# A change to a kernel

A Trainium2 kernel in raw Bass. Each change is traced through the code before it is run; then its result is given, and at the end why.

## The inputs

From the reference program:

~~~python
kernel_name = 'mk_gnn_preln_d4_gnn_r8_eb46f0'
~~~

The reference program's inputs, by name, type and shape:

~~~text
x: float32 [12500, 32]
src: int32 [400000]
dst: int32 [400000]
edge_attr_10: float32 [400000, 10]
edge_attr_3: float32 [400000, 3]
edge_attr_32: float32 [400000, 32]
edge_attr_4: float32 [400000, 4]
edge_attr_8: float32 [400000, 8]
edge_weight: float32 [400000]
L0_gnn_eps: float32 [1]
L1_gnn_W1: float32 [10, 16]
L1_gnn_W2: float32 [16, 896]
L3_gnn_fc_w1: float32 [8, 256]
L3_gnn_fc_w2: float32 [256, 256]
~~~

## The kernel

This version passes the check below. Parts that the changes do not touch are left out, as marked.

~~~python
from contextlib import ExitStack
import concourse.bass as bass
from concourse import mybir
F32 = mybir.dt.float32
BF16 = mybir.dt.bfloat16
I32 = mybir.dt.int32
ALU = mybir.AluOpType
ACT = mybir.ActivationFunctionType
AX = mybir.AxisListType
N, D, E = 12500, 32, 400000
P = 128
T = 5
GE = P * T
G = E // GE
NP, NJ = 125, N // 125
EJ = E // NP
UNROLL = 4
PEEL = G - (G - 2 * UNROLL + 3) // UNROLL * UNROLL
TRASH = P
WIN = P
HI = (N + P - 1) // P
MUL1, OUT1, HID1, EMB1 = 16, 8, 16, 10
MUL3, HID3, EMB3 = 8, 256, 8
EPS = 1e-5
TANH_GAIN = 1.593
class Group:
    def __init__(self, base, i=None):
        self.base, self.i = base, i
    def slot(self, n):
        return self.base % n
    def times(self, per, more=0):
        at = per * self.base + more
        return at if self.i is None else self.i * (per * UNROLL) + at
    def turn(self, n):
        at = self.base // n
        return at if self.i is None else self.i * (UNROLL // n) + at
def wait_count(eng, sem, count):
    if isinstance(count, int) and count <= 0:
        return
    eng.wait_ge(sem, count)
# ... lines 41 to 47 left out
def spread(ap, shape, axis):
    return ap.unsqueeze(axis).to_broadcast(shape)
class Sems:
    def __init__(self, nc, prefix):
        self.nc, self.prefix, self.made = nc, prefix, {}
    def __call__(self, name):
        if name not in self.made:
            self.made[name] = self.nc.alloc_semaphore(f"{self.prefix}_{name}")
        return self.made[name]
    def clear(self):
        self.nc.clear_and_free_semaphores(list(self.made.values()))
        self.nc.all_engine_barrier()
def setup_pass(nc, a):
    with ExitStack() as ctx:
        sem = Sems(nc, "setup")
        sb = lambda name, shape, dt=F32: ctx.enter_context(nc.sbuf_tensor(name, shape, dt))
        zeros = sb("zeros", [P, NJ * D])
        vec = sb("vec", [NP, EJ * 3])
# ... lines 66 to 70 left out
        block = ctx.enter_context(nc.Block())
# ... lines 72 to 107 left out
        def _(act):
            act.wait_ge(lengths, 1)
            nc.scalar.activation(length[:], length[:], ACT.Sqrt).then_inc(roots, 1)
# ... lines 111 to 125 left out
        sem = Sems(nc, f"node{layer}")
        sb = lambda name, shape, dt=F32: ctx.enter_context(nc.sbuf_tensor(f"L{layer}_{name}", shape, dt))
        sums = a["sums_sb"]
        work = sb("work", [NP, NJ * D])
        stat = sb("stat", [NP, NJ])
        deg = sb("deg", [NP, NJ]) if layer == 2 else None
        eps = sb("eps", [NP, 1]) if layer == 1 else None
# ... lines 133 to 135 left out
        parts = sb("parts", [NP, NJ * D * 3], BF16) if layer in (1, 2) else None
        x, h, norm = a["x_sb"], a["h_sb"], a["norm_sb"]
        x3, h3, w3 = (z[:].rearrange("p (j d) -> p j d", d=D) for z in (x, h, work))
        block = ctx.enter_context(nc.Block())
        steps = [0]
        @block.sync
        def _(sp):
            if layer == 1:
                sp.dma_start(eps[:], a["eps"]).then_inc(eps_in, 16)
            if layer == 2:
                sp.dma_start(deg[:], a["deg"][0:N, :].rearrange("(p j) o -> p (j o)", p=NP)).then_inc(deg_in, 16)
        @block.scalar
        def _(act):
            if layer == 2:
                act.wait_ge(deg1_ready, 1)
                nc.scalar.activation(norm[:], norm[:], ACT.Sqrt).then_inc(degroot_ready, 1)
            if layer < 4:
                act.wait_ge(var_ready, 1)
                nc.scalar.activation(stat[:], stat[:], ACT.Sqrt).then_inc(root_ready, 1)
# ... lines 155 to 213 left out
def edge_pass(nc, a, layer):
# ... lines 215 to 220 left out
    LOADS = 16 * (3 + len(attrs) + bool(emb))
    GATHERED = 16 * T * len(gathers)
# ... lines 223 to 225 left out
        sem = a["sems"][layer]
        sb = lambda name, shape, dt=F32: ctx.enter_context(nc.sbuf_tensor(f"g{layer}_{name}", shape, dt))
        ps = lambda name, shape, dt=F32: ctx.enter_context(nc.psum_tensor(f"g{layer}_{name}", shape, dt))
        idx = {n: [sb(f"i_{n}{s}", [P, T], I32) for s in range(UNROLL)] for n in ("src", "dst")}
        row = [sb(f"row{s}", [P, T, P], I32) for s in range(UNROLL)]
        attr = {n: [sb(f"a_{n}{s}", [P, T, width[n]]) for s in range(UNROLL)] for n in attrs}
        embt = [sb(f"embt{s}", [emb, GE]) for s in range(UNROLL)] if emb else None
        got = {n: [sb(f"g_{n}{s}", [P, T, D]) for s in range(2)] for n in gathers}
        msg = [sb(f"msg{s}", [P, T, D]) for s in range(2)] if layer != 2 else got["dst"]
# ... lines 235 to 237 left out
        earlier = sb("earlier", [P, T, P])
        idxf = sb("idxf", [P, T])
        repeat = sb("repeat", [P, T])
        before = sb("before", [P, P])
# ... lines 242 to 244 left out
        gathered = [sem(f"gathered{s}") for s in range(2)]
        scattered = [sem(f"scattered{s}") for s in range(2)]
        v, load_used, got_used, same_ready, slot_ready, msg_ready, sum_ready, summed_ready, const, const2, weights_in, weights_ready = (
            sem(n) for n in ("v", "load_used", "got_used", "same_ready", "slot_ready", "msg_ready", "sum_ready", "summed_ready",
                             "const", "const2", "weights_in", "weights_ready"))
# ... lines 250 to 261 left out
            w1 = sb("w1", [EMB1, HID1])
            w2_in = sb("w2_in", [HID1, 7, MUL1, OUT1])
            w2 = sb("w2", [HID1, 1024])
            vec_w = sb("vec_w", [HID1, MUL1, OUT1])
            vec_w_ready = sem("vec_w_ready")
            ht = [sb(f"ht{s}", [HID1, GE]) for s in range(2)]
            u32 = sb("u32", [P, T, 32])
            v16 = sb("v16", [P, T, MUL1, 3])
            dots = sb("dots", [P, T, MUL1, 3])
            prod = sb("prod", [P, T, 24 * 32])
            prodv = sb("prodv", [P, T, 24 * 16])
            red = sb("red", [P, T, 24])
            redv = sb("redv", [P, T, 24])
            gate = [sb(f"gate{s}", [P, T, 16]) for s in range(2)]
            vout = sb("vout", [P, T, 8, 3])
# ... lines 277 to 280 left out
            w1 = sb("w1", [EMB3, HID3])
            w2_in = sb("w2_in", [P, 2, 4, MUL3, MUL3])
# ... lines 283 to 286 left out
            dots = sb("dots", [P, T, MUL3, 3])
            prods = sb("prods", [P, T, 128])
            prodt = sb("prodt", [P, T, 64])
            prodv = sb("prodv", [P, T * 3, 64])
            rt = sb("rt", [P, T, 8])
            rv = sb("rv", [P, T * 3, 8])
            vout = sb("vout", [P, T, 8, 3])
# ... lines 294 to 298 left out
        block = ctx.enter_context(nc.Block())
# ... lines 300 to 360 left out
            def step(g):
                gather(g)
                if g.base >= 2:
                    scatter(Group(g.base - 2, g.i))
# ... lines 365 to 420 left out
                    vec.tensor_single_scalar(bits[:, 0, :], idx["src"][s][:], P - 1, ALU.bitwise_and)
                    link(vec.tensor_single_scalar(bits[:, 1, :], idx["src"][s][:], 7, ALU.logical_shift_right))
# ... lines 423 to 427 left out
                    link(vec.tensor_add(got["src"][s2][:], got["src"][s2][:], attr["e32"][s][:]))
                    vec.tensor_scalar_max(msg[s2][:], got["src"][s2][:], 0.0).then_inc(msg_ready, 1)
# ... lines 430 to 604 left out
def pipeline(eng, body):
    def plain(step):
        return lambda k: Group(step - k) if 0 <= step - k < G else None
    for step in range(WARM):
        body(plain(step))
    with eng.Fori(0, (G - WARM) // UNROLL) as i:
        for c in range(UNROLL):
            body(lambda k, c=c: Group(WARM + c - k, i))
    for step in range(G, G + DEPTH):
        body(plain(step))
assert (G - WARM) % UNROLL == 0 and WARM > DEPTH + UNROLL
def done(eng, sem, g):
    eng.wait_ge(sem, g.times(1, 1))
def free(eng, sem, g, slots):
    wait_count(eng, sem, g.times(1, 1 - slots))
def arrived(eng, sems, g, adds):
    eng.wait_ge(sems[g.slot(len(sems))], g.turn(len(sems)) * adds + adds)
def fetched(eng, sems, g, adds, slots):
    n = len(sems)
    wait_count(eng, sems[g.slot(n)], g.turn(n) * adds - adds * (slots // n - 1))
def window_setup(nc, a):
    with ExitStack() as ctx:
        sem = Sems(nc, "win")
        sb = lambda name, shape, dt=F32: ctx.enter_context(nc.sbuf_tensor(f"win_{name}", shape, dt))
        GP = G // NP
        dst = sb("dst", [NP, GP, GE], I32)
# ... lines 631 to 634 left out
        negrel = sb("negrel", [NP, GP, GE])
# ... lines 636 to 639 left out
        block = ctx.enter_context(nc.Block())
        @block.sync
        def _(sp):
            sp.dma_start(dst[:].rearrange("p g e -> p (g e)"), a["dst"].rearrange("(p g) q t -> p (g q t)", p=NP)).then_inc(dst_in, 16)
            sp.dma_start(row[:].rearrange("p g e -> p (g e)"), a["dst_row"].rearrange("(p g) e -> p (g e)", p=NP)).then_inc(dst_in, 16)
            sp.wait_ge(v, 6)
            sp.dma_start(a["negrel"].rearrange("(p g) q t -> p (g q t)", p=NP), negrel[:].rearrange("p g e -> p (g e)")).then_inc(out, 16)
            sp.dma_start(a["rel_row"].rearrange("(p g) e -> p (g e)", p=NP), rel_row[:].rearrange("p g e -> p (g e)")).then_inc(out, 16)
            sp.dma_start(a["base"].rearrange("(p g) o -> p (g o)", p=NP), low_i[:]).then_inc(out, 16)
            sp.dma_start(a["span"].rearrange("(p g) o -> p (g o)", p=NP), high[:]).then_inc(out, 16)
            sp.wait_ge(out, 64)
            sp.dma_start(a["base_sb"][:], a["base"].rearrange("g o -> o g")).then_inc(back, 16)
# ... lines 652 to 655 left out
        def _(dve):
            vec = nc.vector
            dve.wait_ge(dst_in, 32)
            vec.tensor_reduce(low[:], dst[:], AX.X, ALU.min).then_inc(v, 1)
            vec.tensor_reduce(high[:], dst[:], AX.X, ALU.max).then_inc(v, 1)
            dve.wait_ge(v, 2)
            vec.tensor_copy(low_i[:], low[:]).then_inc(v, 1)
            vec.tensor_sub(high[:], high[:], low[:]).then_inc(v, 1)
            vec.tensor_tensor(negrel[:], spread(low[:], [NP, GP, GE], 2), dst[:], ALU.subtract).then_inc(v, 1)
            vec.tensor_tensor(rel_row[:], row[:], spread(low[:], [NP, GP, GE], 2), ALU.subtract).then_inc(v, 1)
            dve.wait_ge(back, 32)
            vec.tensor_reduce(widest[:], spans[:], AX.X, ALU.max).then_inc(v, 1)
            dve.wait_ge(v, 7)
            vec.tensor_single_scalar(a["flag_sb"][:], widest[:], float(WIN), ALU.is_lt).then_inc(flag_ready, 1)
    sem.clear()
def window_sums(nc, a, layer):
    with ExitStack() as ctx:
        sem = a["sems"][layer]
        p_all = ctx.enter_context(nc.psum_tensor(f"f{layer}_sums", [NP, NJ * D], F32))
        turned, copied = sem("turned"), sem("copied")
        block = ctx.enter_context(nc.Block())
        @block.tensor
        def _(pe):
            nodes = a["acc_t"][:, 0:N].rearrange("d (p j) -> d p j", j=NJ)
            for j in range(NJ):
                last = nc.tensor.matmul(p_all[:, j * D:(j + 1) * D], nodes[:, :, j], a["ident"][0:D, 0:D], start=True, stop=True)
            last.then_inc(turned, 1)
        @block.vector
        def _(dve):
            dve.wait_ge(turned, 1)
            nc.vector.tensor_copy(a["sums_sb"][:], p_all[:]).then_inc(copied, 1)
            dve.wait_ge(copied, 1)
def table_sums(nc, a, layer):
    with ExitStack() as ctx:
        sem = a["sems"][layer]
        parts = [a["sums_sb"]] + [ctx.enter_context(nc.sbuf_tensor(f"t{layer}_sums{t}", [NP, NJ * D], F32)) for t in range(1, T)]
        sums_in, summed = sem("sums_in"), sem("summed")
        block = ctx.enter_context(nc.Block())
        @block.sync
        def _(sp):
            for t in range(T):
                sp.dma_start(parts[t][:], a["acc"][layer][t][0:N, :].rearrange("(p j) d -> p (j d)", p=NP)).then_inc(sums_in, 16)
        @block.vector
        def _(dve):
            dve.wait_ge(sums_in, 16 * T)
            for t in range(1, T):
                nc.vector.tensor_add(parts[0][:], parts[0][:], parts[t][:]).then_inc(summed, 1)
                dve.wait_ge(summed, t)
def clear_tables(nc, a, layer):
    with ExitStack() as ctx:
        sem = a["sems"][layer]
        zeros = ctx.enter_context(nc.sbuf_tensor(f"z{layer}_zeros", [P, NJ * D], F32))
        zeroed, zero_out = sem("zeroed"), sem("zero_out")
        block = ctx.enter_context(nc.Block())
        @block.gpsimd
        def _(pool):
            pool.memset(zeros[:], 0.0).then_inc(zeroed, 1)
        @block.sync
        def _(sp):
            sp.wait_ge(zeroed, 1)
            for rows in a["acc"][layer]:
                sp.dma_start(rows[0:N, :].rearrange("(p r) d -> p (r d)", p=NP), zeros[0:NP, :]).then_inc(zero_out, 16)
# ... lines 718 to 728 stand in the diff
        dist = self.dist[g.slot(2)]
        free(act, self.hot_ready, g, 2)
        for t in range(T):
            last = self.nc.scalar.activation(dist[:, t, :], self.a["row_iota"][:], ACT.Abs, bias=negrel[:, t:t + 1])
        last.then_inc(self.dist_ready, 1)
        done(act, self.dist_ready, g)
        free(act, self.acc_ready, g, 2)
        self.nc.scalar.activation(self.hot[g.slot(2)][:], dist[:], ACT.Relu, scale=-1.0, bias=1.0).then_inc(self.hot_ready, 1)
    def sum_window(self, pe, g, msg, msg_ready):
        done(pe, self.hot_ready, g)
        done(pe, msg_ready, g)
# ... lines 740 to 753 stand in the diff
def window_pass_0(nc, a):
    LOADS, GATHERED = 16 * 3, 16 * T
    with ExitStack() as ctx:
        sem = a["sems"][0]
        sb, ps = tensors(nc, ctx, "w0")
        w = WindowPass(nc, a, 0, sb, ps)
        idx = [sb(f"idx{s}", [P, T], I32) for s in range(UNROLL)]
        edge = [sb(f"edge{s}", [P, T, D]) for s in range(UNROLL)]
        negrel = [sb(f"negrel{s}", [P, T]) for s in range(UNROLL)]
        rows = [sb(f"rows{s}", [P, T, D]) for s in range(2)]
        msg = [sb(f"msg{s}", [P, T, D]) for s in range(2)]
# ... lines 765 to 772 left out
        gathered = [sem(f"gathered{s}") for s in range(2)]
        bits_ready, bitf_ready, deg_hot_ready, added, msg_ready, zero_ready, deg_ready, deg_copied, deg_out = (
            sem(n) for n in ("bits_ready", "bitf_ready", "deg_hot_ready", "added", "msg_ready", "zero_ready",
                             "deg_ready", "deg_copied", "deg_out"))
        block = ctx.enter_context(nc.Block())
        @block.sync
        def _(sp):
            def step(at):
                if g := at(0):
                    s, k = g.slot(UNROLL), g.times(1)
                    fetched(sp, gathered, g, GATHERED, UNROLL)
                    sp.nop(nofuse=True)
                    free(sp, msg_ready, g, UNROLL)
                    free(sp, w.hot_ready, g, UNROLL)
                    sp.dma_start(idx[s][:], pick(a["src"], k)).then_inc(loaded[s], 16)
                    sp.dma_start(edge[s][:].rearrange("p t d -> p (t d)"), pick(a["e32"], k)).then_inc(loaded[s], 16)
                    sp.dma_start(negrel[s][:], pick(a["negrel"], k)).then_inc(loaded[s], 16)
# ... lines 790 to 794 left out
        def _(pool):
            pool.memset(no_hot[:], 0.0).then_inc(zero_ready, 1)
            def step(at):
                if g := at(0):
                    s2 = g.slot(2)
                    free(pool, msg_ready, g, 2)
                    pool.nop(nofuse=True)
                    arrived(pool, loaded, g, LOADS)
                    pool.nop(nofuse=True)
                    gather_rows(pool, a["table"][0], idx[g.slot(UNROLL)], rows[s2], gathered[s2])
            pipeline(pool, step)
        @block.vector
        def _(dve):
            vec = nc.vector
            def step(at):
# ... lines 810 to 832 left out
        def _(act):
            def step(at):
                if g := at(1):
                    arrived(act, loaded, g, LOADS)
                    w.one_hot(act, g, negrel[g.slot(UNROLL)])
            pipeline(act, step)
# ... lines 839 to 842 left out
            def step(at):
                if g := at(1):
                    s2 = g.slot(2)
                    done(pe, deg_hot_ready, g)
                    for t in range(T):
                        nc.tensor.matmul(p_deg[:], hot_hi[s2][:, t, :], hot_lo[s2][:, t, :], start=False, stop=False, skip_group_check=True)
                    w.sum_window(pe, g, msg[s2], msg_ready)
            pipeline(pe, step)
            nc.tensor.matmul(p_deg[:], no_hot[:, 0:HI], no_hot[:], start=False, stop=True, skip_group_check=True).then_inc(deg_ready, 1)
def gather_rows(pool, table, idx, rows, sem):
    for t in range(T):
        pool.indirect_dma_start(out=rows[:, t, :], out_offset=None, in_=table[0:N, :],
                                in_offset=bass.IndirectOffsetOnAxis(ap=idx[:, t:t + 1], axis=0)).then_inc(sem, 16)
def load_weights_3(nc, w2_in, w2):
    vec = nc.vector
# ... lines 858 to 863 left out
        last = vec.tensor_copy(w2[:, k, 192:256].rearrange("h (o u) -> h o u", u=8), r[3])
    return last
def window_pass_3(nc, a):
    LOADS, GATHERED = 16 * 4, 16 * T
    with ExitStack() as ctx:
        sem = a["sems"][3]
        sb, ps = tensors(nc, ctx, "w3")
        w = WindowPass(nc, a, 3, sb, ps)
        idx = [sb(f"idx{s}", [P, T], I32) for s in range(UNROLL)]
        harm = [sb(f"harm{s}", [P, T, 4]) for s in range(UNROLL)]
        embt = [sb(f"embt{s}", [EMB3, GE]) for s in range(UNROLL)]
        negrel = [sb(f"negrel{s}", [P, T]) for s in range(UNROLL)]
        rows = [sb(f"rows{s}", [P, T, D]) for s in range(2)]
        msg = [sb(f"msg{s}", [P, T, D]) for s in range(2)]
        w1 = sb("w1", [EMB3, HID3])
        w2_in = sb("w2_in", [P, 2, 4, MUL3, MUL3])
# ... lines 880 to 883 left out
        dots = sb("dots", [P, T, MUL3, 3])
        prods = sb("prods", [P, T, 128])
        prodt = sb("prodt", [P, T, 64])
        prodv = sb("prodv", [P, T * 3, 64])
        rt = sb("rt", [P, T, 8])
        rv = sb("rv", [P, T * 3, 8])
        vout = sb("vout", [P, T, 8, 3])
# ... lines 891 to 893 left out
        gathered = [sem(f"gathered{s}") for s in range(2)]
        dots_ready, x_ready, w_used, red_ready, vout_ready, msg_ready, h_mm, ht_ready, w_mm, weights_in, weights_ready = (
            sem(n) for n in ("dots_ready", "x_ready", "w_used", "red_ready", "vout_ready", "msg_ready", "h_mm", "ht_ready",
                             "w_mm", "weights_in", "weights_ready"))
        block = ctx.enter_context(nc.Block())
# ... lines 899 to 916 left out
        def _(pool):
            def step(at):
                if g := at(0):
                    s2 = g.slot(2)
                    free(pool, msg_ready, g, 2)
                    pool.nop(nofuse=True)
                    arrived(pool, loaded, g, LOADS)
                    pool.nop(nofuse=True)
                    gather_rows(pool, a["table"][3], idx[g.slot(UNROLL)], rows[s2], gathered[s2])
            pipeline(pool, step)
        @block.vector
        def _(dve):
# ... lines 929 to 931 left out
            def step(at):
                if g := at(1):
# ... lines 934 to 950 left out
                    for t in range(T):
                        last = vec.tensor_mul(prodv[:, 3 * t:3 * t + 3, :].rearrange("p k (w u) -> p k w u", u=8),
# ... lines 953 to 970 left out
        def _(act):
            def step(at):
                if g := at(1):
# ... lines 974 to 976 left out
                    for k in range(2):
                        last = nc.scalar.activation(ht[s2][:, k, :], p_h[k][:, 0:GE], ACT.Relu,
                                                    scale=0.5 / 16.0 * (1.0 / 128.0) ** 0.5 / (E / N) ** 0.5)
                    last.then_inc(ht_ready, 1)
# ... lines 981 to 984 left out
        def _(pe):
            pe.wait_ge(weights_ready, 1)
            def step(at):
                if g := at(1):
# ... lines 989 to 991 left out
                    for k in range(2):
                        for c0, c1 in ((0, 512), (512, GE)):
                            last = nc.tensor.matmul(p_h[k][:, c0:c1], w1[:, k * P:(k + 1) * P], embt[s][:, c0:c1], start=True, stop=True)
                    last.then_inc(h_mm, 1)
                if g := at(2):
                    w.sum_window(pe, g, msg[g.slot(2)], msg_ready)
                if g := at(1):
                    done(pe, ht_ready, g)
                    free(pe, w_used, g, 1)
                    for t in range(T):
                        for k in range(2):
                            last = nc.tensor.matmul(p_w[:, t * 256:(t + 1) * 256], ht[g.slot(2)][:, k, t * P:(t + 1) * P], w2[:, k, :],
                                                    start=k == 0, stop=k == 1)
                    last.then_inc(w_mm, 1)
            pipeline(pe, step)
class WindowGather:
    def __init__(self, nc, a, layer, sb, ps, p_rows=None):
        self.nc, self.a, self.layer, sem = nc, a, layer, a["sems"][layer]
# ... lines 1010 to 1016 stand in the diff
        sp.nop(nofuse=True)
        base = sp.value_load(self.a["base_sb"][0:1, bass.ds(k, 1)], min_val=0, max_val=N - 1)
        sp.dma_start(self.rel_row[s][:], self.a["rel_row"][bass.ds(k, 1), :].to_broadcast([P, GE])).then_inc(sem, 16)
        sp.dma_start(self.nodes[s][:], self.a["split"][self.layer][bass.ds(base, WIN), :]).then_inc(sem, 16)
    def one_hot(self, dve, g):
        free(dve, self.rows_ready, g, 2)
        self.nc.vector.tensor_scalar(self.hot[g.slot(2)][:], self.rel_row[g.slot(UNROLL)][:], self.a["col_iota"][:, 0:1], None,
                                     ALU.is_equal).then_inc(self.hot_ready, 1)
    def product(self, pe, g):
        done(pe, self.hot_ready, g)
        nodes = self.nodes[g.slot(UNROLL)]
        for t in range(T):
            for part in range(3):
# ... lines 1030 to 1035 stand in the diff
        sem = a["sems"][2]
        sb, ps = tensors(nc, ctx, "w2")
        w = WindowGather(nc, a, 2, sb, ps)
        idx = [sb(f"idx{s}", [P, T], I32) for s in range(UNROLL)]
        row = [sb(f"row{s}", [P, T, P], I32) for s in range(UNROLL)]
        msg = [sb(f"msg{s}", [P, T, D]) for s in range(2)]
        summed = [sb(f"summed{s}", [P, T, D]) for s in range(4)]
        slot_idx = [sb(f"slot_idx{s}", [P, T], I32) for s in range(4)]
        same = [sb(f"same{s}", [P, T, P]) for s in range(2)]
        earlier = sb("earlier", [P, T, P])
# ... lines 1046 to 1053 left out
        msg_ready, sum_ready, summed_ready = sem("msg_ready"), sem("sum_ready"), sem("summed_ready")
        block = ctx.enter_context(nc.Block())
        @block.sync
        def _(sp):
            def step(at):
                if g := at(0):
                    s, k = g.slot(UNROLL), g.times(1)
                    free(sp, same_ready, g, UNROLL)
                    free(sp, w.rows_ready, g, UNROLL)
                    w.load(sp, g, loaded[s])
                    sp.dma_start(idx[s][:], pick(a["src"], k)).then_inc(loaded[s], 16)
                    sp.dma_start(row[s][:].rearrange("p t q -> p (t q)"),
                                 a["src_row"][bass.ds(k, 1), :].to_broadcast([P, GE])).then_inc(loaded[s], 16)
            pipeline(sp, step)
        @block.gpsimd
        def _(pool):
            def step(at):
# ... lines 1071 to 1087 left out
        def _(dve):
            vec = nc.vector
            def step(at):
                if g := at(1):
# ... lines 1092 to 1098 left out
                    vec.tensor_tensor(same[s2][:], row[s][:], spread(idxf[:], [P, T, P], 2), ALU.is_equal).then_inc(same_ready, 1)
                    done(dve, same_ready, g)
                    vec.tensor_mul(earlier[:], same[s2][:], spread(a["before"][:], [P, T, P], 1)).then_inc(earlier_ready, 1)
                    vec.tensor_scalar(other[:], idxf[:], -1.0, a["trash"][:, 0:1], ALU.mult, ALU.add)
                    done(dve, earlier_ready, g)
                    vec.tensor_reduce(repeat[:], earlier[:], AX.X, ALU.add).then_inc(repeat_ready, 1)
# ... lines 1105 to 1113 left out
        def _(pe):
            def step(at):
# ... lines 1116 to 1119 left out
                if g := at(2):
# ... lines 1121 to 1123 left out
                    free(pe, summed_ready, g, 1)
                    pe.nop(nofuse=True)
                    for t in range(T):
                        last = nc.tensor.matmul(p_sum[:, t, :], same[s2][:, t, :], msg[s2][:, t, :], start=True, stop=True)
                    last.then_inc(sum_ready, 1)
            pipeline(pe, step)
        @block.scalar
        def _(act):
            def step(at):
# ... lines 1133 to 1139 stand in the diff
                    nc.scalar.copy(summed[g.slot(4)][:], p_sum[:]).then_inc(summed_ready, 1)
# ... lines 1141 to 1152 stand in the diff
        "deg": dram("deg", (HI * P, 1)),
    }
    a.update({
        "split": {layer: dram(f"split{layer}", (N + WIN, 3 * D), BF16) for layer in (1, 2)},
        "negrel": dram("negrel", (G, P, T)), "rel_row": dram("rel_row", (G, GE), BF16),
        "base": dram("base", (G, 1), I32), "span": dram("span", (G, 1)),
    })
    unit = dram("unit", (E, 3))
    a["unit"] = unit.rearrange("(p e) c -> p (e c)", p=NP)
    with ExitStack() as ctx:
        held = {
            "x_sb": ([NP, NJ * D], F32), "h_sb": ([NP, NJ * D], F32), "sums_sb": ([NP, NJ * D], F32), "norm_sb": ([NP, NJ], F32),
            "acc_t": ([D, N + WIN], F32), "base_sb": ([1, G], I32), "flag_sb": ([1, 1], I32),
            "row_iota": ([P, P], F32), "col_iota": ([P, 1], F32), "trash": ([P, 1], F32), "before": ([P, P], F32), "ident": ([P, P], F32),
        }
        for name, (shape, dt) in held.items():
            a[name] = ctx.enter_context(nc.sbuf_tensor(name, shape, dt))
        a["sems"] = [Sems(nc, f"edge{layer}") for layer in range(4)]
# ... lines 1171 to 1183 stand in the diff
                    clear_tables(nc, a, layer)
                edge_pass(nc, a, layer)
                if layer != 2:
                    table_sums(nc, a, layer)
            if layer == 2:
                table_sums(nc, a, layer)
            a["sems"][layer].clear()
        node_pass(nc, a, 4)
def kernel(x, src, dst, edge_attr_10, edge_attr_3, edge_attr_32, edge_attr_4, edge_attr_8, edge_weight,
# ... lines 1193 to 1199 left out
    arrays = {
# ... lines 1201 to 1203 left out
        "src_row": columns(src).reshape(G, GE),
        "dst_row": columns(dst).reshape(G, GE),
        "emb10": columns(edge_attr_10),
        "vec3": c(np.asarray(edge_attr_3).reshape(NP, EJ * 3)),
        "e32": c(np.asarray(edge_attr_32).reshape(G, P, T * 32)),
        "e4": c(np.asarray(edge_attr_4).reshape(G, P, T * 4)),
        "emb8": columns(edge_attr_8),
        "weight": c(np.asarray(edge_weight).reshape(G, P, T)),
# ... lines 1212 to 1217 stand in the diff
    nc = bacc.Bacc("TRN2", target_bir_lowering=False, num_devices=1)
    args = [nc.dram_tensor(name, z.shape, mybir.dt.from_np(z.dtype), kind="ExternalInput").ap() for name, z in arrays.items()]
    out = nc.dram_tensor("out", (NP, NJ * D), F32, kind="ExternalOutput").ap()
    build(nc, *args, out)
    r = run_bass_kernel_spmd(nc, [arrays], core_ids=[0])
    return r.results[0]["out"].reshape(N, D)
~~~

## The check

Each version is built for the chip and then run in the instruction-level simulator with its race detector on. The run must end, and the outputs must be finite and agree with the reference within bounds. A version can fail by a data race, a semaphore race, a deadlock, NaN or inf, wrong values, a read of memory that it has not written, or a refusal by the build. The simulator fills memory that was never written with NaN and refuses most reads of bytes that still belong to an earlier tile. The race detector takes semaphore waits and drains, with what follows from them, as order. Queue order serves between TensorE's matmuls and transposes, except in the row-tile case below; on another engine it does not order a compute instruction's write after an earlier compute instruction's read, whatever the distance. It also counts as data races, when nothing orders them, two engines on one PSUM bank and 32-partition quadrant, reads included; two matmuls from different row tiles of one tiling mode into one bank and quadrant; and two Pool instructions in which different Q7 cores both read or both write the same 16 partitions, the cores being counted from each operand's start partition. A wait on an engine's compute instruction covers its earlier compute instructions. Most reads of SBUF or PSUM bytes last written under another tensor's name are refused, padding included.

## Change 1, to the kernel above

~~~diff
--- before.py
+++ after.py
@@ -718,11 +718,11 @@
                 sp.dma_start(rows[N:N + TRASH, :], zeros[0:TRASH, 0:D]).then_inc(zero_out, 16)
             sp.wait_ge(zero_out, 32 * T)
 class WindowPass:
-    def __init__(self, nc, a, layer, sb, ps):
+    def __init__(self, nc, a, layer, sb, ps, p_acc=None):
         self.nc, self.a, sem = nc, a, a["sems"][layer]
         self.dist = [sb(f"dist{s}", [P, T, WIN]) for s in range(2)]
         self.hot = [sb(f"hot{s}", [P, T, WIN]) for s in range(2)]
-        self.p_acc = ps("p_acc", [D, WIN])
+        self.p_acc = ps("p_acc", [D, WIN])[:] if p_acc is None else p_acc
         self.dist_ready, self.hot_ready, self.acc_ready, self.acc_added = (
             sem(n) for n in ("dist_ready", "hot_ready", "acc_ready", "acc_added"))
     def one_hot(self, act, g, negrel):
@@ -740,14 +740,14 @@
         free(pe, self.acc_added, g, 1)
         pe.nop(nofuse=True)
         for t in range(T):
-            last = self.nc.tensor.matmul(self.p_acc[:], msg[:, t, :], self.hot[g.slot(2)][:, t, :], start=t == 0, stop=t == T - 1)
+            last = self.nc.tensor.matmul(self.p_acc, msg[:, t, :], self.hot[g.slot(2)][:, t, :], start=t == 0, stop=t == T - 1)
         last.then_inc(self.acc_ready, 1)
     def add_window(self, dve, g):
         base = dve.value_load(self.a["base_sb"][0:1, bass.ds(g.times(1), 1)], min_val=0, max_val=N - 1)
         done(dve, self.acc_ready, g)
         free(dve, self.acc_added, g, 1)
         nodes = self.a["acc_t"][:, bass.ds(base, WIN)]
-        self.nc.vector.tensor_add(nodes, nodes, self.p_acc[:]).then_inc(self.acc_added, 1)
+        self.nc.vector.tensor_add(nodes, nodes, self.p_acc).then_inc(self.acc_added, 1)
 def tensors(nc, ctx, prefix):
     return (lambda name, shape, dt=F32: ctx.enter_context(nc.sbuf_tensor(f"{prefix}_{name}", shape, dt)),
             lambda name, shape, dt=F32: ctx.enter_context(nc.psum_tensor(f"{prefix}_{name}", shape, dt)))
@@ -1010,7 +1010,7 @@
         self.rel_row = [sb(f"rel_row{s}", [P, GE], BF16) for s in range(UNROLL)]
         self.nodes = [sb(f"nodes{s}", [WIN, 3 * D], BF16) for s in range(UNROLL)]
         self.hot = [sb(f"hot_t{s}", [WIN, GE], BF16) for s in range(2)]
-        self.p_rows = ps("p_rows", [P, T, D])
+        self.p_rows = ps("p_rows", [P, T, D])[:] if p_rows is None else p_rows
         self.hot_ready, self.rows_ready = sem("hot_t_ready"), sem("rows_ready")
     def load(self, sp, g, sem):
         s, k = g.slot(UNROLL), g.times(1)
@@ -1030,6 +1030,290 @@
                 last = self.nc.tensor.matmul(self.p_rows[:, t, :], self.hot[g.slot(2)][:, t * P:(t + 1) * P],
                                              nodes[:, part * D:(part + 1) * D], start=part == 0, stop=part == 2)
         last.then_inc(self.rows_ready, 1)
+def window_pass_1(nc, a):
+    LOADS_A, LOADS_B, GATHERED = 16 * 4, 16 * 3, 16 * T
+    SPLIT = 3
+    with ExitStack() as ctx:
+        sem = a["sems"][1]
+        sb, ps = tensors(nc, ctx, "w1")
+        p_low = ps("p_low", [P, 512])
+        p_rows = p_low[:, 0:T * D].rearrange("p (t d) -> p t d", d=D)
+        w = WindowPass(nc, a, 1, sb, ps, p_low[0:D, 256:256 + WIN])
+        wg = WindowGather(nc, a, 1, sb, ps, p_rows)
+        p_wv = [ps(f"p_wv{s}", [P, P])[:] for s in range(2)]
+        p_sgt = ps("p_sgt", [P, T, 24])
+        p_he = ps("p_he", [P, 1024])
+        p_xt = p_he[0:SPLIT * 32, :]
+        p_xe = [ps(f"p_xe{s}", [P, 512]) for s in range(2)]
+        idx = [sb(f"idx{s}", [P, T], I32) for s in range(UNROLL)]
+        embt = [sb(f"embt{s}", [EMB1, GE]) for s in range(UNROLL)]
+        unit = [sb(f"unit{s}", [P, T, 3]) for s in range(UNROLL)]
+        weight = [sb(f"weight{s}", [P, T]) for s in range(UNROLL)]
+        negrel = [sb(f"negrel{s}", [P, T]) for s in range(UNROLL)]
+        rows = [sb(f"rows{s}", [P, T, D]) for s in range(2)]
+        x32 = [sb(f"x32{s}", [P, T, 32]) for s in range(2)]
+        v16 = [sb(f"v16{s}", [P, T, MUL1, 3]) for s in range(UNROLL)]
+        dots = sb("dots", [P, T, MUL1, 3])
+        dot2 = sb("dot2", [P, T, MUL1])
+        xs = [sb(f"xs{s}", [P, T, SPLIT, 32], BF16) for s in range(2)]
+        rest = [sb(f"rest{s}", [P, T, 32]) for s in range(2)]
+        xt = [sb(f"xt{s}", [SPLIT * 32, GE], BF16) for s in range(2)]
+        he = [sb(f"he{s}", [P, GE]) for s in range(UNROLL)]
+        prod = [sb(f"prod{s}", [P, 4, P]) for s in range(2)]
+        prodv = sb("prodv", [P, T, 24 * 16])
+        redv = sb("redv", [P, T, 24])
+        vout = sb("vout", [P, T, 8, 3])
+        vsum = sb("vsum", [P, T, 8, 3])
+        act_sg = [sb(f"act_sg{s}", [P, T, 16]) for s in range(2)]
+        gate = [sb(f"gate{s}", [P, T, 16]) for s in range(2)]
+        msg = [sb(f"msg{s}", [P, T, D]) for s in range(2)]
+        w1 = sb("w1", [EMB1, 8, HID1])
+        w2_in = sb("w2_in", [HID1, 7, MUL1, OUT1])
+        w2_uh = sb("w2_uh", [P, 2, 7, OUT1])
+        wc = sb("wc", [P, 4, 24])
+        vec_w = sb("vec_w", [HID1, MUL1, OUT1])
+        vec_w2 = sb("vec_w2", [HID1, MUL1, OUT1])
+        wv = sb("wv", [HID1, P])
+        ident_b = sb("ident_b", [P, P], BF16)
+        pick_f = sb("pick_f", [SPLIT * 32, 4, P])
+        pick_b = sb("pick_b", [SPLIT * 32, 4, P], BF16)
+        loaded_a = [sem(f"loaded_a{s}") for s in range(UNROLL)]
+        loaded_b = [sem(f"loaded_b{s}") for s in range(UNROLL)]
+        gathered = [sem(f"gathered{s}") for s in range(2)]
+        (he_mm, he_ready, src_copied, dst_copied, dots_ready, dot2_ready, q_ready, high_ready, rest_ready, mid_ready, low_ready,
+         xt_mm, xt_ready, xe_ready, prod_ready, sgt_tile, wv_ready, wv_used, redv_ready, vout_ready, vsum_ready, tanh_ready,
+         gate_ready, gate_copied, msg_ready, weights_in, vec_w_ready, vec_w2_ready, weights_ready, picks, picks_ready) = (
+            sem(n) for n in ("he_mm", "he_ready", "src_copied", "dst_copied", "dots_ready", "dot2_ready", "q_ready", "high_ready",
+                             "rest_ready", "mid_ready", "low_ready", "xt_mm", "xt_ready", "xe_ready", "prod_ready", "sgt_tile",
+                             "wv_ready", "wv_used", "redv_ready", "vout_ready", "vsum_ready", "tanh_ready", "gate_ready",
+                             "gate_copied", "msg_ready", "weights_in", "vec_w_ready", "vec_w2_ready", "weights_ready",
+                             "picks", "picks_ready"))
+        block = ctx.enter_context(nc.Block())
+        @block.sync
+        def _(sp):
+            for u in range(8):
+                sp.dma_start(w1[:, u, :], a["w1_1"]).then_inc(weights_in, 16)
+            sp.dma_start(w2_in[:], a["w2_1"]).then_inc(weights_in, 16)
+            sp.dma_start(w2_uh[:], a["w2_uh"]).then_inc(weights_in, 16)
+            def step(at):
+                if g := at(0):
+                    s, k = g.slot(UNROLL), g.times(1)
+                    fetched(sp, gathered, g, GATHERED, UNROLL)
+                    sp.nop(nofuse=True)
+                    free(sp, wg.rows_ready, g, UNROLL)
+                    free(sp, he_mm, g, UNROLL)
+                    wg.load(sp, g, loaded_a[s])
+                    sp.dma_start(idx[s][:], pick(a["src"], k)).then_inc(loaded_a[s], 16)
+                    sp.dma_start(embt[s][:], pick(a["emb1"], k)).then_inc(loaded_a[s], 16)
+                if g := at(1):
+                    s, k = g.slot(UNROLL), g.times(1)
+                    free(sp, msg_ready, g, UNROLL)
+                    free(sp, w.hot_ready, g, UNROLL)
+                    sp.dma_start(unit[s][:].rearrange("p t c -> p (t c)"), pick(a["unit"], k)).then_inc(loaded_b[s], 16)
+                    sp.dma_start(weight[s][:], pick(a["weight"], k)).then_inc(loaded_b[s], 16)
+                    sp.dma_start(negrel[s][:], pick(a["negrel"], k)).then_inc(loaded_b[s], 16)
+            pipeline(sp, step)
+        @block.gpsimd
+        def _(pool):
+            pool.memset(pick_f[:], 0.0).then_inc(picks, 1)
+            for b in range(4):
+                for part in range(SPLIT):
+                    pool.wait_ge(picks, b * SPLIT + part + 1)
+                    view = pick_f[:, b, :].rearrange("p (u h) -> p u h", h=HID1)
+                    pool.affine_select(out=view, in_=view, compare_op=ALU.not_equal, fill=1.0, base=-(32 * part + 8 * b),
+                                       pattern=[[-1, 8], [0, HID1]], channel_multiplier=1).then_inc(picks, 1)
+            def step(at):
+                if g := at(2):
+                    s, s2 = g.slot(UNROLL), g.slot(2)
+                    v = v16[s]
+                    arrived(pool, loaded_b, g, LOADS_B)
+                    done(pool, src_copied, g)
+                    done(pool, dst_copied, g)
+                    free(pool, q_ready, g, 1)
+                    nc.gpsimd.tensor_mul(dots[:], v[:], spread(unit[s][:], [P, T, MUL1, 3], 2)).then_inc(dots_ready, 1)
+                    done(pool, dots_ready, g)
+                    nc.gpsimd.tensor_add(dot2[:], dots[:, :, :, 0], dots[:, :, :, 1]).then_inc(dot2_ready, 1)
+                    done(pool, dot2_ready, g)
+                    nc.gpsimd.tensor_add(x32[s2][:, :, 16:32], dot2[:], dots[:, :, :, 2]).then_inc(q_ready, 1)
+                if g := at(0):
+                    s2 = g.slot(2)
+                    free(pool, src_copied, g, 2)
+                    pool.nop(nofuse=True)
+                    arrived(pool, loaded_a, g, LOADS_A)
+                    pool.nop(nofuse=True)
+                    gather_rows(pool, a["table"][1], idx[g.slot(UNROLL)], rows[s2], gathered[s2])
+            pipeline(pool, step)
+        @block.vector
+        def _(dve):
+            vec = nc.vector
+            dve.wait_ge(weights_in, 160)
+            for half in range(2):
+                for o, (i_x, i_q) in enumerate(((0, 1), (2, 3))):
+                    vec.tensor_copy(wc[:, half, 8 * o:8 * o + 8], w2_uh[:, half, i_x, :])
+                    vec.tensor_copy(wc[:, 2 + half, 8 * o:8 * o + 8], w2_uh[:, half, i_q, :])
+                vec.tensor_scalar_mul(wc[:, half, 16:24], w2_uh[:, half, 4, :], 0.25)
+                vec.tensor_scalar_mul(wc[:, 2 + half, 16:24], w2_uh[:, half, 6, :], 0.25 * 1.5 ** 0.5)
+            vec.tensor_copy(ident_b[:], a["ident"][:])
+            vec.tensor_scalar_mul(vec_w[:], w2_in[:, 6, :, :], -0.25 * (1.5 ** 0.5) / 3.0).then_inc(vec_w_ready, 1)
+            vec.tensor_scalar_mul(vec_w2[:], w2_in[:, 5, :, :], 0.25 * 3.0 ** -0.5).then_inc(vec_w2_ready, 1)
+            dve.wait_ge(picks, 4 * SPLIT + 1)
+            vec.tensor_copy(pick_b[:], pick_f[:])
+            dve.wait_ge(vec_w_ready, 1)
+            dve.wait_ge(vec_w2_ready, 1)
+            vec.tensor_add(wv[:].rearrange("h (w u) -> h w u", u=MUL1), vec_w[:].rearrange("h u w -> h w u"),
+                           vec_w2[:].rearrange("h u w -> h w u")).then_inc(weights_ready, 1)
+            def tile_products(g, t):
+                b = (g.base * T + t) % 2
+                dve.wait_ge(xe_ready, g.times(T, t + 1))
+                wait_count(dve, sgt_tile, g.times(T, t - 1))
+                vec.tensor_mul(prod[b][:], p_xe[b][:].rearrange("p (i e) -> p i e", e=P),
+                               spread(he[g.slot(UNROLL)][:, t * P:(t + 1) * P], [P, 4, P], 1)).then_inc(prod_ready, 1)
+                dve.wait_ge(wv_ready, g.times(T, t + 1))
+                if t == 0:
+                    free(dve, redv_ready, g, 1)
+                vec.tensor_mul(prodv[:, t, :].rearrange("p (k w u) -> p k w u", w=8, u=16),
+                               spread(p_wv[b].rearrange("p (w u) -> p w u", u=16), [P, 3, 8, 16], 1),
+                               spread(v16[g.slot(UNROLL)][:, t, :, :].rearrange("p u k -> p k u"), [P, 3, 8, 16], 2)).then_inc(wv_used, 1)
+            def step(at):
+                if g := at(1):
+                    arrived(dve, loaded_a, g, LOADS_A)
+                    wg.one_hot(dve, g)
+                if g := at(3):
+                    tile_products(g, 0)
+                    tile_products(g, 1)
+                if g := at(2):
+                    s2 = g.slot(2)
+                    done(dve, high_ready, g)
+                    free(dve, low_ready, g, 2)
+                    vec.tensor_sub(rest[s2][:], x32[s2][:], xs[s2][:, :, 0, :]).then_inc(rest_ready, 1)
+                if g := at(3):
+                    tile_products(g, 2)
+                if g := at(2):
+                    s2 = g.slot(2)
+                    done(dve, mid_ready, g)
+                    vec.tensor_sub(xs[s2][:, :, 2, :], rest[s2][:], xs[s2][:, :, 1, :]).then_inc(low_ready, 1)
+                if g := at(3):
+                    tile_products(g, 3)
+                    tile_products(g, 4)
+                if g := at(4):
+                    w.add_window(dve, g)
+                if g := at(3):
+                    s, s2 = g.slot(UNROLL), g.slot(2)
+                    dve.wait_ge(wv_used, g.times(T, T))
+                    free(dve, vsum_ready, g, 1)
+                    vec.tensor_reduce(redv[:], prodv[:].rearrange("p t (o u) -> p t o u", u=16), AX.X, ALU.add).then_inc(redv_ready, 1)
+                    done(dve, tanh_ready, g)
+                    vec.tensor_mul(vout[:], spread(p_sgt[:, :, 16:24], [P, T, 8, 3], 3), spread(unit[s][:], [P, T, 8, 3], 2)).then_inc(vout_ready, 1)
+                    free(dve, gate_copied, g, 2)
+                    vec.scalar_tensor_tensor(gate[s2][:], act_sg[s2][:], TANH_GAIN, spread(weight[s][:], [P, T, 16], 2),
+                                             ALU.mult, ALU.mult).then_inc(gate_ready, 1)
+                    done(dve, redv_ready, g)
+                    done(dve, vout_ready, g)
+                    free(dve, msg_ready, g, 1)
+                    vec.tensor_add(vsum[:], vout[:], redv[:].rearrange("p t (k w) -> p t w k", w=8)).then_inc(vsum_ready, 1)
+                    done(dve, vsum_ready, g)
+                    done(dve, gate_ready, g)
+                    free(dve, w.acc_ready, g, 2)
+                    vec.tensor_mul(msg[s2][:, :, 8:32].rearrange("p t (w k) -> p t w k", k=3), vsum[:],
+                                   spread(gate[s2][:, :, 8:16], [P, T, 8, 3], 3)).then_inc(msg_ready, 1)
+            pipeline(dve, step)
+        @block.scalar
+        def _(act):
+            def step(at):
+                if g := at(1):
+                    s, s2 = g.slot(UNROLL), g.slot(2)
+                    arrived(act, gathered, g, GATHERED)
+                    free(act, low_ready, g, 2)
+                    wait_count(act, wv_used, g.times(T, T - T * UNROLL))
+                    nc.scalar.copy(x32[s2][:, :, 0:8], rows[s2][:, :, 0:8])
+                    nc.scalar.copy(v16[s][:, :, 0:8, :].rearrange("p t u k -> p t (u k)"), rows[s2][:, :, 8:32]).then_inc(src_copied, 1)
+                    done(act, wg.rows_ready, g)
+                    nc.scalar.copy(x32[s2][:, :, 8:16], p_rows[:, :, 0:8])
+                    nc.scalar.copy(v16[s][:, :, 8:16, :].rearrange("p t u k -> p t (u k)"), p_rows[:, :, 8:32]).then_inc(dst_copied, 1)
+                    done(act, he_mm, g)
+                    wait_count(act, prod_ready, g.times(T, T - T * UNROLL))
+                    wait_count(act, wv_ready, g.times(T, T - T * UNROLL))
+                    nc.scalar.activation(he[s][:], p_he[:, 0:GE], ACT.Relu, scale=0.2 ** 0.5 / 4.0).then_inc(he_ready, 1)
+                if g := at(2):
+                    s2 = g.slot(2)
+                    done(act, q_ready, g)
+                    free(act, xt_mm, g, 2)
+                    nc.scalar.copy(xs[s2][:, :, 0, :], x32[s2][:]).then_inc(high_ready, 1)
+                    done(act, rest_ready, g)
+                    nc.scalar.copy(xs[s2][:, :, 1, :], rest[s2][:]).then_inc(mid_ready, 1)
+                if g := at(3):
+                    arrived(act, loaded_b, g, LOADS_B)
+                    w.one_hot(act, g, negrel[g.slot(UNROLL)])
+                if g := at(2):
+                    done(act, xt_mm, g)
+                    wait_count(act, xe_ready, g.times(T, -T))
+                    nc.scalar.copy(xt[g.slot(2)][:], p_xt[:, 0:GE]).then_inc(xt_ready, 1)
+                if g := at(3):
+                    s2 = g.slot(2)
+                    act.wait_ge(sgt_tile, g.times(T, T))
+                    free(act, gate_ready, g, 2)
+                    nc.scalar.activation(act_sg[s2][:], p_sgt[:, :, 0:16], ACT.Tanh, scale=1.0 / 32 ** 0.5).then_inc(tanh_ready, 1)
+                    done(act, gate_ready, g)
+                    free(act, w.acc_ready, g, 2)
+                    nc.scalar.copy(msg[s2][:, :, 0:8], gate[s2][:, :, 0:8]).then_inc(gate_copied, 1)
+            pipeline(act, step)
+        @block.tensor
+        def _(pe):
+            def expand(g, t):
+                b = (g.base * T + t) % 2
+                wait_count(pe, prod_ready, g.times(T, t - 1))
+                for i in range(4):
+                    last = nc.tensor.matmul(p_xe[b][:, i * P:(i + 1) * P], pick_b[:, i, :], xt[g.slot(2)][:, t * P:(t + 1) * P],
+                                            start=True, stop=True)
+                last.then_inc(xe_ready, 1)
+                wait_count(pe, wv_used, g.times(T, t - 1))
+                nc.tensor.matmul(p_wv[b], he[g.slot(UNROLL)][0:HID1, t * P:(t + 1) * P], wv[:], start=True, stop=True
+                                 ).then_inc(wv_ready, 1)
+            def contract(g, t):
+                b = (g.base * T + t) % 2
+                pe.wait_ge(prod_ready, g.times(T, t + 1))
+                if t == 0:
+                    free(pe, tanh_ready, g, 1)
+                    free(pe, vout_ready, g, 1)
+                for i in range(4):
+                    last = nc.tensor.matmul(p_sgt[:, t, :], prod[b][:, i, :], wc[:, i, :], start=i == 0, stop=i == 3)
+                last.then_inc(sgt_tile, 1)
+            pe.wait_ge(weights_ready, 1)
+            def step(at):
+                if g := at(3):
+                    done(pe, xt_ready, g)
+                    done(pe, he_ready, g)
+                    expand(g, 0)
+                    expand(g, 1)
+                if g := at(1):
+                    s = g.slot(UNROLL)
+                    arrived(pe, loaded_a, g, LOADS_A)
+                    free(pe, dst_copied, g, 1)
+                    free(pe, w.acc_added, g, 4)
+                    wg.product(pe, g)
+                    free(pe, he_ready, g, 1)
+                    free(pe, xt_ready, g, 2)
+                    for c0, c1 in ((0, 512), (512, GE)):
+                        last = nc.tensor.matmul(p_he[:, c0:c1], w1[:].rearrange("k u h -> k (u h)"), embt[s][:, c0:c1], start=True, stop=True)
+                    last.then_inc(he_mm, 1)
+                if g := at(4):
+                    done(pe, gate_copied, g)
+                    pe.wait_ge(dst_copied, g.times(1, 4) if at(1) else G)
+                    w.sum_window(pe, g, msg[g.slot(2)], msg_ready)
+                for t in range(T):
+                    if g := at(3):
+                        contract(g, t)
+                        if t + 2 < T:
+                            expand(g, t + 2)
+                    if t == 3 and (g := at(2)):
+                        done(pe, low_ready, g)
+                        free(pe, xt_ready, g, 1)
+                        pe.wait_ge(he_ready, g.times(1, 2 if at(1) else 1))
+                        for e in range(T):
+                            last = nc.tensor.matmul(p_xt[:, e * P:(e + 1) * P], xs[g.slot(2)][:, e, :, :].rearrange("p s i -> p (s i)"),
+                                                    ident_b[:], start=True, stop=True)
+                        last.then_inc(xt_mm, 1)
+            pipeline(pe, step)
 def window_pass_2(nc, a):
     LOADS, SCATTERED = 16 * 4, 16 * T
     with ExitStack() as ctx:
@@ -1133,7 +1417,7 @@
                 if g := at(1):
                     done(act, w.rows_ready, g)
                     free(act, sum_ready, g, 2)
-                    nc.scalar.copy(msg[g.slot(2)][:], w.p_rows[:]).then_inc(msg_ready, 1)
+                    nc.scalar.copy(msg[g.slot(2)][:], w.p_rows).then_inc(msg_ready, 1)
                 if g := at(2):
                     done(act, sum_ready, g)
                     fetched(act, scattered, g, SCATTERED, 4)
@@ -1141,12 +1425,12 @@
             pipeline(act, step)
 def pick(table, at):
     return table[bass.ds(at, 1), :, :].rearrange("g p c -> (g p) c")
-def build(nc, x, src, dst, src_row, dst_row, emb10, vec3, e32, e4, emb8, weight, eps, w1_1, w2_1, w1_3, w2_3, out):
+def build(nc, x, src, dst, src_row, dst_row, emb10, vec3, e32, e4, emb8, weight, eps, w1_1, w2_1, w2_uh, w1_3, w2_3, out):
     def dram(name, shape, dt=F32):
         return nc.dram_tensor(name, shape, dt, kind="Internal").ap()
     a = {
         "x": x, "src": src, "dst": dst, "src_row": src_row, "dst_row": dst_row, "e32": e32, "e4": e4,
-        "weight": weight, "eps": eps, "emb1": emb10, "emb3": emb8, "out": out,
+        "weight": weight, "eps": eps, "w2_uh": w2_uh, "emb1": emb10, "emb3": emb8, "out": out,
         "w1_1": w1_1, "w2_1": w2_1, "w1_3": w1_3, "w2_3": w2_3, "unit_in": vec3,
         "table": [dram(f"table{i}", (N + WIN, D)) for i in range(4)],
         "acc": [[dram(f"acc{i}_{t}", (N + TRASH, D)) for t in range(T)] for i in range(4)],
@@ -1171,13 +1455,13 @@
         setup_pass(nc, a)
         window_setup(nc, a)
         a["unit"] = unit.rearrange("(g p t) c -> g p (t c)", p=P, t=T)
-        windowed = {0: window_pass_0, 1: lambda nc, a: None, 2: window_pass_2, 3: window_pass_3}
+        windowed = {0: window_pass_0, 1: window_pass_1, 2: window_pass_2, 3: window_pass_3}
         for layer in range(4):
             node_pass(nc, a, layer)
             fits = nc.values_load(a["flag_sb"][0:1, 0:1], min_val=0, max_val=1)
-            with nc.If(fits == (5 if layer == 1 else 1)):
+            with nc.If(fits == 1):
                 windowed[layer](nc, a)
-                if layer in (0, 3):
+                if layer != 2:
                     window_sums(nc, a, layer)
             with nc.Else():
                 if layer != 2:
@@ -1212,6 +1496,7 @@
         "eps": c(np.broadcast_to(np.asarray(L0_gnn_eps).reshape(1, 1), (NP, 1))),
         "w1_1": c(np.asarray(L1_gnn_W1)),
         "w2_1": c(np.asarray(L1_gnn_W2).reshape(HID1, 7, MUL1, OUT1)),
+        "w2_uh": c(np.asarray(L1_gnn_W2).reshape(HID1, 7, 2, 8, OUT1).transpose(3, 0, 2, 1, 4).reshape(P, 2, 7, OUT1)),
         "w1_3": c(np.asarray(L3_gnn_fc_w1)),
         "w2_3": c(np.asarray(L3_gnn_fc_w2).reshape(2, P, 4, MUL3, MUL3).transpose(1, 0, 2, 3, 4)),
     }
~~~

### Trace

1. The diff, hunk by hunk.
   - `WindowPass`: takes `p_acc`, uses it as an AP in `sum_window` and `add_window`.
   - `WindowGather`: the constructor uses `p_rows` when it is given.
   - `window_pass_1`: new. PSUM `p_low`, `p_wv` x2, `p_sgt`, `p_he` (aliased by `p_xt`), `p_xe` x2. SBUF tensors, about 45 semaphores and five engine streams.
   - `window_pass_2`: `w.p_rows` loses its `[:]`.
   - `build`: new argument `w2_uh`. Layer 1 takes the windowed branch when `fits == 1`, then `window_sums`.
   - `kernel`: adds array `w2_uh`.

2. Plumbing. Both AP defaults carry `[:]`, so layers 0, 2 and 3 are unchanged. The dictionary order `w1_1, w2_1, w2_uh, w1_3, w2_3` equals the parameter order. `w2_uh` reshapes to (16,7,2,8,8), then transposes to (u,h,half,path,o), giving [128,2,7,8]. That matches partition u*16+h of `w1[:, u, :]`.

3. Space. PSUM: `p_low` 1, `p_wv` 2, `p_sgt` 1, `p_he` 2, `p_xe` 2 gives eight banks at one bank per small tensor. That fits exactly; no other PSUM tensor is live. SBUF: held tensors about 93 KB, this pass about 79 KB, far under 208 KiB.

4. Trip depth. `at(4)` needs `DEPTH` of at least 4. G = 625, and `WARM > DEPTH + UNROLL` with (625-WARM) divisible by 4 allows WARM 9 with DEPTH 4. The definitions are left out, so this stays open. With DEPTH 4 the last step is 628, which serves group 624 at `at(4)`.

5. Loads. `loaded_a` gets rel_row, nodes, idx, embt = 64 = `LOADS_A`; `loaded_b` gets unit, weight, negrel = 48. For g=8, `fetched` waits for 4*80-80 = 240 on `gathered[0]`, which is groups 0, 2, 4, so idx slot 0 is free. `rows_ready` 5 frees rel_row and nodes, `he_mm` 5 frees embt. Is DVE's read of `unit` and `weight` unordered, since DVE never waits on `loaded_b`? It waits on `tanh_ready`, and ACT waited on `loaded_b` before that. Closed. Can later gathers satisfy an earlier wait? The gather of g+2 waits on `src_copied` of g, after ACT has seen the full count. No.

6. The shared bank `p_low`. At step n, PE runs product(n-1), then sum_window(n-4). `free(pe, w.acc_added, g, 4)` with g=n-1 waits for n-4, so window n-5, the last summed, has been read by DVE. `free(pe, dst_copied, g, 1)` covers ACT's previous read. Before sum_window, `g.times(1, 4)` is n, so ACT has finished reading rows n-1. DVE's read of window n-4 follows `acc_ready`; ACT's next read follows product(n), which waits for `acc_added` n-3. All three engines are ordered. Does `start` on p_acc harm p_rows? The Trainium skill's PSUM page says it clears bits over the bank and written quadrants, not data, and the row groups are closed. At n=626 `at(1)` is None and the wait becomes G=625, reachable.

7. The alias `p_he`/`p_xt`. The he matmul of n-1 waits for `he_ready` n-1 and `xt_ready` n-2, so p_xt of n-3 has been copied. The p_xt matmul of n-2 waits for `he_ready` (n-2)+2 = n, so he n-1 is out. At n=626 it waits for 625. Columns 0:512 and 512:640 respect banks, and `p_xt` blocks of 128 do too.

8. Tile slots, m = 5g+t, b = m%2; a Fori trip adds 20 tiles, so parity holds. `expand` waits for `prod_ready` and `wv_used` at m-1, tile m-2 done. `tile_products` waits for `xe_ready` m+1, `sgt_tile` m-1, `wv_ready` m+1. `contract` waits for `prod_ready` m+1, and at t=0 for tanh and vout of g-1. Tanh reads p_sgt after all five tiles, vout after tanh, so the two readers do not collide.

9. Deadlock? Step n, PE: expand 0,1 need xt and he of n-3, from ACT step n-1. Product needs DVE's one_hot, first in DVE's step. Sum_window needs `dst_copied` n; ACT's `at(1)` needs rows(n-1), already issued, `low_ready` n-2 and `wv_used` 5(n-4), both from step n-1. DVE does tiles 0,1, then `rest`, which needs ACT high(n-2), which needs Pool q(n-2), which needs copies from ACT step n-1. Tile 2 needs expand 2 after contract 0; low needs ACT mid; tile 3 needs expand 3 after contract 1. At t=3 PE waits for low, issued by DVE before tile 3. ACT's xt copy needs `xt_mm`, then tanh needs five contracts. No cycle.

10. SBUF reuse. `v16` slot: `wv_used` 5(g-3) covers DVE, and Pool's read precedes it through q, high, rest, low and xt. `he` slot: `prod_ready` and `wv_ready` at 5(g-3) cover DVE and PE. `x32`: `low_ready` g-1 covers rest, and ACT's own high through `rest_ready`. `xs`: `xt_mm` g-1; DVE's part is behind `mid_ready`. `xt`: `xe_ready` 5(g-1). `gate`: `gate_copied` covers ACT; is DVE's own read by msg(g-2) covered? `free(dve, msg_ready, g, 1)` in the previous step already waited for it. `prodv` by `redv_ready`, `redv` and `vout` by `vsum_ready`, `vsum` by `msg_ready`, `msg` by `acc_ready` g-1. Pool's `dots` and `dot2` by `q_ready` g.

11. Setup. `picks` counts 1 + 12 = 13, which DVE awaits. Each in-place `affine_select` waits for its predecessor and sets p = 32*part+8*b+u. `weights_in` 160 = ten DMAs. `weights_ready` covers wc, ident_b and pick_b earlier on DVE.

12. Legality. Every DVE instruction has at most one PSUM input; Pool touches SBUF only. Access patterns have three free dims at most. Matmul pairs share dtype: bf16 pick_b with xt and xs with ident_b, fp32 elsewhere. All matmul operands start at partition 0, so no different row tiles meet. N is at most 512.

13. Values. Three bf16 parts restore x nearly to fp32. he has 0.2**0.5/4 = sqrt(2/10)/sqrt(16). Path 6 splits into q*unit and -v/3 with the same sqrt(1.5)/4; path 5 is 1/sqrt(3) of path 4. redv is (k w), read as `p t w k`. Weight enters once through gate. x32 is fully written (0:8, 8:16, 16:32).

14. First writes elsewhere. `table[1]`, `split[1]` and a cleared `acc_t` must come from node_pass, whose body is left out. The printed `parts` for layers 1 and 2 agrees with both splits being filled. No clear of `acc_t` is printed in `WindowPass` or this pass; that point stays open.

15. Weighing. No fault follows from the printed lines. The riskiest access is p_acc in one bank with p_rows, closed by `pe.wait_ge(dst_copied, g.times(1, 4) if at(1) else G)` and `free(pe, w.acc_added, g, 4)`. The remaining doubt is in DEPTH and the hidden clearing of acc_t. A pass is forecast.

Verdict before the run: it passes the check (chance of passing: 83 in 100).

### Result

The version passed the check.

## Why change 1 passed

A near version failed with a data race:

~~~text
PsumBankConflict: PSUM bank conflict (core 0): DVE READ(w1_p_red) and the earlier PE WRITE(w1_p_red) both use PSUM bank 1, partitions 0-31, and nothing orders them: the earlier instruction is PE instruction #49 and engine DVE is only synchronized with PE instructions through #44.
Prior Instruction I-2749 :  PE Matmult out=[dt.float32@w1_p_red_set+128:[[512, 128], [1, 128]]] in=[dt.float32@w1_wv_set:[[128, 16], [1, 128]], dt.float32@w1_he0_set+128:[[640, 16], [1, 128]]] start_tensor_calc=True stop_tensor_calc=True tile_size=(32, 128) tile_position=(0, 0)  update:S[edge1_wv_ready]++1
[cut]
~~~

From that version to this one (the hunks that bear on the fault; 6 others are left out):

~~~diff
--- before.py
+++ after.py
@@ -1055,12 +1038,11 @@
         sb, ps = tensors(nc, ctx, "w1")
         p_low = ps("p_low", [P, 512])
-        p_red = ps("p_red", [P, 512])
         p_rows = p_low[:, 0:T * D].rearrange("p (t d) -> p t d", d=D)
         w = WindowPass(nc, a, 1, sb, ps, p_low[0:D, 256:256 + WIN])
         wg = WindowGather(nc, a, 1, sb, ps, p_rows)
-        p_wv = [p_red[:, s * P:(s + 1) * P] for s in range(2)]
-        p_sgt = p_red[:, 256:256 + T * 24].rearrange("p (t o) -> p t o", o=24)
+        p_wv = [ps(f"p_wv{s}", [P, P])[:] for s in range(2)]
+        p_sgt = ps("p_sgt", [P, T, 24])
         p_he = ps("p_he", [P, 1024])
-        p_xt = ps("p_xt", [SPLIT * 32, 1024])
+        p_xt = p_he[0:SPLIT * 32, :]
         p_xe = [ps(f"p_xe{s}", [P, 512]) for s in range(2)]
         idx = [sb(f"idx{s}", [P, T], I32) for s in range(UNROLL)]
~~~

The pass holds where TensorE and VectorE work on adjacent tiles. `expand` writes `p_wv[b]` for tile m after `wait_count(pe, wv_used, g.times(T, t - 1))`. That count is m-1, so DVE has finished only tiles up to m-2 and may still be reading tile m-1.

This is sound because `p_wv = [ps(f"p_wv{s}", [P, P])[:] for s in range(2)]` gives the two slots separate tensors in separate banks, and `p_sgt` a third. Within a slot, DVE waits `wv_ready` m+1 before reading and PE waits for tile m-2 before overwriting.

In the near version `p_wv` and `p_sgt` were column ranges of one `p_red`. The message names a PE write at `w1_p_red_set+128`, updating `edge1_wv_ready`, with `he0+128` as input: slot 1, a t = 1 tile. PE #49 is five instructions past #44, the size of one `expand` (four `p_xe` matmuls and one `p_wv`). So #44 is likely the previous tile's `p_wv` matmul, and the DVE read is likely of `p_wv[0]`. The columns are disjoint, but the bank and quadrant are the same.

The deciding rule is the check's, and the Trainium skill's PSUM page gives it too: engines are kept apart by bank and quadrant, not by address. The two-slot count orders slots, not a bank.

On a chip. No chip run of this version is shown, and a pass in the simulator leaves that open.

The trace in hindsight. The forecast was right. Steps 3 and 8 decided it together: eight banks with one per `p_wv` slot, and tile counts that protect each slot. Step 3 took one bank per small tensor without a printed line; the pass supports it.

Step 9 is false in two places. It says "xt and he of n-3, from ACT step n-1", but he of n-3 is written by ACT at `at(1)`, in step n-2; only xt comes from step n-1. It also says `low_ready` n-2 and `wv_used` 5(n-4) are "both from step n-1", but `wv_used` 5(n-4) completes with group n-5, in step n-2. Both producers are earlier, so the no-cycle finding stands.

Step 12 is false where it says "fp32 elsewhere": `wg.product` multiplies `self.hot` and `self.nodes` of `WindowGather`, both declared BF16. That pair still shares a dtype, so the legality finding stands.

Steps 4 and 14 rested on left-out lines; the pass settles `DEPTH` and the clearing of `acc_t` for this check.

To carry over. When a double-buffered PSUM tile is carved from a larger tensor, check whether its slots share a bank: a wait that lets the writer run one slot ahead of a reader on another engine is safe only if the slots lie in different banks or quadrants.
